# A change to a kernel

A Trainium2 kernel in Tile for eight cores. Each change is traced through the code before it is run; then its result is given, and at the end why.

## The inputs

From the reference program:

~~~python
kernel_name = 'mk_vit_tower_d1_tok_img4096_r4_60071d'
~~~

The reference program's inputs, by name, type and shape, before any split over the cores:

~~~text
x: bfloat16 [16, 128, 64, 2]
L0_tok_log_dt: bfloat16 [128]
L0_tok_B: bfloat16 [128, 64, 2]
L0_tok_inv_A_real: bfloat16 [128, 64]
L0_tok_A_imag: bfloat16 [128, 64]
L0_attn_wq: bfloat16 [4096, 1024]
L0_attn_wk: bfloat16 [1024, 1024]
L0_attn_wv: bfloat16 [1024, 1024]
L0_attn_wo: bfloat16 [1024, 4096]
L0_ffn_W: bfloat16 [1024, 1024]
L0_ffn_bias: bfloat16 [1024]
L0_ffn_A: bfloat16 [16, 16, 1024]
L0_ffn_Bf: bfloat16 [16, 1024, 16]
L0_ffn_coeffs: bfloat16 [16]
L0_ffn_scales: bfloat16 [16]
~~~

## The kernel

This version passes the check below. Parts that the changes do not touch are left out, as marked.

~~~python
# ... lines 1 to 4 stand in the diff
BF = mybir.dt.bfloat16
ACT = mybir.ActivationFunctionType
ALU = mybir.AluOpType
AX = mybir.AxisListType
R8 = ("core_a", "core_b", "hbm")
GROUPS = [list(range(8))]
MAGIC = 12582912.0
def input_shard_spec():
    return {
        "x": (None, R8, None, None),
        "L0_tok_log_dt": (R8,),
        "L0_tok_B": (R8, None, None),
        "L0_tok_inv_A_real": (R8, None),
        "L0_tok_A_imag": (R8, None),
        "L0_attn_wq": (R8, None),
        "L0_attn_wk": (R8, None),
        "L0_attn_wv": (R8, None),
        "L0_attn_wo": (R8, None),
        "L0_ffn_W": (R8, None),
        "L0_ffn_Bf": (None, R8, None),
    }
def _consts():
    import ml_dtypes
    p = np.arange(128)
    half = (p >= 64).astype(np.float64)
    inv = 1.0 / 10000.0 ** (np.arange(0, 128, 2, dtype=np.float64) / 128)
    ang = np.arange(128)[None, :] * inv[p % 64][:, None]
    cos = np.cos(ang)
    sin = np.sin(ang) * np.where(p < 64, -1.0, 1.0)[:, None]
    mask = np.where(np.arange(128)[None, :] <= p[:, None], 0.0, -1e30)
    f = np.zeros((128, 128 + 128 + 128 + 128 + 16 + 8), np.float32)
    f[:, 0:128] = np.arange(128)[None, :]
    f[:, 128:256] = cos
    f[:, 256:384] = sin
    f[:, 384:512] = mask
    f[:, 512:520] = 128.0 * np.arange(8)[None, :]
    f[:, 520:528] = 128.0 * np.arange(8)[None, :]
    k = 528
    f[:, k + 0] = np.where(half, 0.5, 0.25)
    f[:, k + 1] = np.where(half, 0.0, 0.25)
    f[:, k + 2] = np.where(half, 0.75, 0.0)
    f[:, k + 3] = np.where(half, 0.0, -1.0)
    f[:, k + 4] = np.where(half, 1.0, 0.0)
    f[:, k + 5] = 1e-5
    f[:, k + 6] = 0.25
    f[:, k + 7] = 1.0
    b = np.zeros((128, 256), np.float32)
    b[:, 0:128] = np.eye(128)
    b[:, 128:256] = 1.0 / 1024
# ... lines 54 to 59 stand in the diff
    cf_d = nc.inline_tensor(cf_np, name="cst_f")
    cb_d = nc.inline_tensor(cb_np, name="cst_b")
    with tc.sbuf_pool(name="const", bufs=1) as cp, tc.sbuf_pool(
        name="work", bufs=2
    ) as wp, tc.sbuf_pool(name="nat", bufs=3) as np_, tc.psum_pool(name="mm", bufs=4) as pmm, tc.psum_pool(
        name="sc", bufs=2
    ) as psc, tc.psum_pool(name="tr", bufs=2) as ptr:
        cf = cp.tile([128, 536], F32, name="cf")
        cb = cp.tile([128, 256], BF, name="cb")
        ident = cb[:, 0:128]
        ones = cb[:, 128:256]
        iota = cf[:, 0:128]
        K = 528
        wv_all = cp.tile([128, 8, 8, 128], BF, name="wv_all")
        wk_all = cp.tile([128, 8, 8, 128], BF, name="wk_all")
        wq_all = [cp.tile([128, 8, 8, 128], BF, name=f"wq_all{j}") for j in range(4)]
        wo_all = [cp.tile([128, 8, 8, 128], BF, name=f"wo_all{j}") for j in range(2)]
        xT = cp.tile([128, 8, 2, 8, 16], BF, name="xT")
        shared = [wv_all, wk_all, *wq_all, *wo_all, xT]
        prm_b = cp.tile([16, 320], BF, name="prm_b")
        ld_b = cp.tile([128, 16], BF, name="ld_b")
        xn = cp.tile([128, 2, 128], BF, name="xn")
        nc.sync.dma_start(out=cf[:], in_=cf_d[:, :])
        nc.scalar.dma_start(out=cb[:], in_=cb_d[:, :])
        nc.scalar.dma_start(out=ld_b[:], in_=ins["L0_tok_log_dt"][:].partition_broadcast(128))
        nc.sync.dma_start(out=prm_b[:, 0:64], in_=ins["L0_tok_inv_A_real"][:, :])
        nc.sync.dma_start(out=prm_b[:, 64:128], in_=ins["L0_tok_A_imag"][:, :])
        nc.sync.dma_start(out=prm_b[:, 128:256], in_=ins["L0_tok_B"][:, :, :].rearrange("h n r -> h (n r)"))
        nc.scalar.dma_start(
            out=xn[:],
            in_=ins["x"][:, :, :, :].rearrange("(t c) h n r -> (c h) t (n r)", t=2)
            if False
            else ins["x"][:, :, :, :].rearrange("c h n r -> (c h) (n r)").rearrange("(t p) f -> p t f", p=128),
        )
        nat = {}
        def load_nat(name, ap):
            t = np_.tile([128, 1024], BF, name="nat")
            nc.sync.dma_start(out=t[:], in_=ap)
            nat[name] = t
        bias_b = cp.tile([128, 1024], BF, name="bias_b")
        early = tc.sbuf_pool(name="early", bufs=1)
        ep = early.__enter__()
        dt = cp.tile([128, 16], F32, name="dt")
        S.activation(dt[:], ld_b[:], ACT.Exp)
        pt = psc.tile([128, 512], F32, name="sc")
        prm = ep.tile([128, 4, 16], F32, name="prm")
        srcs = [
            prm_b[:, 0:64],
            prm_b[:, 64:128],
            prm_b[:, 128:256].rearrange("h (n r) -> h n r", r=2)[:, :, 0],
            prm_b[:, 128:256].rearrange("h (n r) -> h n r", r=2)[:, :, 1],
        ]
        dup = ep.tile([16, 4, 2, 64], BF, name="dup")
        for i, s in enumerate(srcs):
            V.tensor_copy(dup[:, i, :, :], s.unsqueeze(1).to_broadcast([16, 2, 64]))
        for i in range(4):
            T.matmul(
                pt[:, i * 16 : (i + 1) * 16],
                lhsT=dup[:, i, :, :].rearrange("h a n -> h (a n)"),
                rhs=ident[0:16, 0:16],
                start=True,
                stop=True,
            )
        V.tensor_copy(prm[:].rearrange("p a h -> p (a h)"), pt[:, 0:64])
        ai, Br, Bi = prm[:, 1, :], prm[:, 2, :], prm[:, 3, :]
        sm = ep.tile([128, 24, 16], F32, name="sm")
        def s_(i):
            return sm[:, i, :]
        ar, dar, f0, E, t0, t1, rden = (s_(i) for i in range(7))
        S.activation(ar, prm[:, 0, :], ACT.Exp)
        V.tensor_scalar(ar, ar, -1.0, None, op0=ALU.mult)
        V.tensor_tensor(dar, ar, dt[:], op=ALU.mult)
        V.tensor_tensor(t0, ai, dt[:], op=ALU.mult)
        V.tensor_scalar(t0, t0, 1.0 / (2 * math.pi), None, op0=ALU.mult)
        V.tensor_scalar(t1, t0, MAGIC, MAGIC, op0=ALU.add, op1=ALU.subtract)
        V.tensor_tensor(f0, t0, t1, op=ALU.subtract)
        ph = ep.tile([128, 16, 128], F32, name="ph")
        pu = ep.tile([128, 16, 128], F32, name="pu")
        V.tensor_tensor(
            ph[:],
            f0.unsqueeze(2).to_broadcast([128, 16, 128]),
            iota.unsqueeze(1).to_broadcast([128, 16, 128]),
            op=ALU.mult,
        )
        V.tensor_scalar(pu[:], ph[:], cf[:, K : K + 1], MAGIC, op0=ALU.add, op1=ALU.add)
        V.scalar_tensor_tensor(
# ... lines 146 to 149 left out
            op0=ALU.subtract,
            op1=ALU.subtract,
# ... lines 152 to 154 left out
        V.tensor_tensor(
            pa[:, :, 0:16],
            f0.unsqueeze(2).to_broadcast([128, 16, 16]),
            cf[:, 512:528].unsqueeze(1).to_broadcast([128, 16, 16]),
            op=ALU.mult,
        )
        V.tensor_scalar(pa[:, :, 0:8], pa[:, :, 0:8], 0.25, None, op0=ALU.add)
        V.tensor_scalar(pa[:, :, 16], f0, cf[:, K + 1 : K + 2], None, op0=ALU.add)
        V.tensor_scalar(pa[:, :, 17], f0, cf[:, K + 2 : K + 3], None, op0=ALU.add)
        V.tensor_scalar(pau[:], pa[:], MAGIC, MAGIC, op0=ALU.add, op1=ALU.subtract)
        V.tensor_tensor(pa[:], pa[:], pau[:], op=ALU.subtract)
        mb = ep.tile([128, 16, 128], BF, name="mb")
        for h in range(16):
            S.activation(mb[:, h, :], iota, ACT.Exp, scale=dar[:, h : h + 1])
        ma = ep.tile([128, 16, 8], F32, name="ma")
        V.tensor_tensor(
            ma[:],
            dar.unsqueeze(2).to_broadcast([128, 16, 8]),
            cf[:, 512:520].unsqueeze(1).to_broadcast([128, 16, 8]),
            op=ALU.mult,
        )
        S.activation(ma[:], ma[:], ACT.Exp)
        S.activation(E, dar, ACT.Exp)
        vb = ep.tile([128, 16, 128], BF, name="vb")
        ph2pi = s_(20)[:, 0:1]
        V.tensor_scalar(ph2pi, cf[:, K : K + 1], 2 * math.pi, None, op0=ALU.mult)
        S.activation(pa[:], pa[:], ACT.Sin, scale=2 * math.pi)
        S.activation(vb[:], ph[:], ACT.Sin, scale=-2 * math.pi, bias=ph2pi)
        V.tensor_tensor(vb[:], vb[:], mb[:], op=ALU.mult)
        X1, X2, U1, U2, G1, G2 = (s_(i) for i in range(7, 13))
        V.tensor_tensor(X1, E, pa[:, :, 16], op=ALU.mult)
        V.tensor_scalar(X1, X1, cf[:, K + 3 : K + 4], None, op0=ALU.add)
        V.tensor_tensor(X2, E, pa[:, :, 17], op=ALU.mult)
        V.tensor_scalar(X2, X2, cf[:, K + 4 : K + 5], None, op0=ALU.add)
        V.tensor_tensor(t0, ar, ar, op=ALU.mult)
        V.tensor_tensor(t1, ai, ai, op=ALU.mult)
        V.tensor_tensor(t0, t0, t1, op=ALU.add)
        V.reciprocal(rden, t0)
        V.tensor_scalar(rden, rden, 2.0, None, op0=ALU.mult)
        def lin(o, a, p, b, q, op):
            V.tensor_tensor(t0, a, p, op=ALU.mult)
            V.tensor_tensor(t1, b, q, op=ALU.mult)
            V.tensor_tensor(o, t0, t1, op=op)
        lin(U1, X1, ar, X2, ai, ALU.add)
        lin(U2, X1, ai, X2, ar, ALU.subtract)
        V.tensor_tensor(U1, U1, rden, op=ALU.mult)
        V.tensor_tensor(U2, U2, rden, op=ALU.mult)
        lin(G1, Br, U1, Bi, U2, ALU.add)
        lin(G2, Br, U2, Bi, U1, ALU.subtract)
        W1 = cp.tile([128, 16, 8], BF, name="W1")
        W2 = cp.tile([128, 16, 8], BF, name="W2")
        wa = ep.tile([128, 4, 16, 8], F32, name="wa")
        ca, sa = pa[:, :, 0:8], pa[:, :, 8:16]
        g1b = G1.unsqueeze(2).to_broadcast([128, 16, 8])
        g2b = G2.unsqueeze(2).to_broadcast([128, 16, 8])
        V.tensor_tensor(wa[:, 0], g1b, ca, op=ALU.mult)
        V.tensor_tensor(wa[:, 1], g2b, sa, op=ALU.mult)
        V.tensor_tensor(wa[:, 2], g2b, ca, op=ALU.mult)
        V.tensor_tensor(wa[:, 3], g1b, sa, op=ALU.mult)
        V.tensor_tensor(wa[:, 0], wa[:, 0], wa[:, 1], op=ALU.add)
        V.tensor_tensor(wa[:, 2], wa[:, 2], wa[:, 3], op=ALU.subtract)
        V.tensor_tensor(W1[:], wa[:, 0], ma[:], op=ALU.mult)
        V.tensor_tensor(W2[:], wa[:, 2], ma[:], op=ALU.mult)
        xri = ep.tile([128, 2, 16, 16], BF, name="xri")
        xd = ep.tile([128, 2, 2, 2, 64], BF, name="xd")
        for t in range(2):
            for r in range(2):
                V.tensor_copy(
                    xd[:, t, r, :, :],
                    xn[:, t, :].rearrange("p (n r) -> p n r", r=2)[:, :, r].unsqueeze(1).to_broadcast([128, 2, 64]),
                )
        px = psc.tile([128, 512], F32, name="sc")
        for t in range(2):
            for r in range(2):
                T.matmul(
                    px[:, (r * 2 + t) * 128 : (r * 2 + t + 1) * 128],
                    lhsT=xd[:, t, r, :, :].rearrange("p a n -> p (a n)"),
                    rhs=ident,
                    start=True,
                    stop=True,
                )
        S.activation(
            xri[:].rearrange("p r h c -> p r c h"),
            px[:].rearrange("p (r c h) -> p r c h", r=2, c=16),
            ACT.Copy,
        )
        P12 = ep.tile([128, 2, 16, 8, 16], BF, name="P12", tag="pu")
        P1, P2 = P12[:, 0], P12[:, 1]
        for P, r, W in ((P1, 0, W1), (P2, 1, W2)):
            for a in range(2):
                hs = slice(a * 8, a * 8 + 8)
                V.tensor_tensor(
                    P[:, hs],
                    xri[:, r, hs].unsqueeze(2).to_broadcast([128, 8, 8, 16]),
                    W[:, hs].unsqueeze(3).to_broadcast([128, 8, 8, 16]),
                    op=ALU.mult,
                )
        for a in range(2):
            hs = slice(a * 8, a * 8 + 8)
            V.tensor_tensor(P1[:, hs], P1[:, hs], P2[:, hs], op=ALU.add)
        xs = ep.tile([128, 16, 8, 16], BF, name="xs")
        for q in range(4):
            pk = pmm.tile([128, 512], F32, name="mm")
            for i in range(4):
                h = q * 4 + i
                T.matmul(
                    pk[:, i * 128 : (i + 1) * 128],
                    lhsT=vb[:, h, :],
                    rhs=P1[:, h].rearrange("p a c -> p (a c)"),
                    start=True,
                    stop=True,
                )
            o = xs[:, :, :, q * 4 : q * 4 + 4]
            i_ = pk[:].rearrange("p (h a c) -> p c a h", h=4, a=8)
            if q % 2:
                V.tensor_copy(o, i_)
            else:
                S.activation(o, i_, ACT.Copy)
        def prep(name, centre, alt):
            w = nat[name]
            dst = np_.tile([128, 1024], BF, name="snd")
            if centre:
                nm = wp.tile([128, 1], F32, name="nmean")
                V.tensor_reduce(nm[:], w[:], axis=AX.X, op=ALU.add)
                V.tensor_scalar(nm[:], nm[:], -1.0 / 1024, None, op0=ALU.mult)
                V.tensor_scalar(w[:], w[:], nm[:], None, op0=ALU.add)
            p = ptr.tile([128, 1024], BF, name="tr")
            for a in range(8):
                T.transpose(p[:, a * 128 : (a + 1) * 128], w[:, a * 128 : (a + 1) * 128], ident)
            if alt:
                V.tensor_copy(dst[:], p[:])
# ... lines 286 to 352 stand in the diff
        V.tensor_tensor(mean[:], mean[:], mean[:], op=ALU.mult)
# ... lines 354 to 359 stand in the diff
            T.matmul(
                prt[:, c : c + 1],
                lhsT=rstd[0:1, c * 128 : (c + 1) * 128],
                rhs=cf[0:1, K + 7 : K + 8],
                start=True,
# ... lines 365 to 589 stand in the diff
~~~

## The check

Each version is built for the chip and then run in the instruction-level simulator with its race detector on. The run must end, and the outputs must be finite and agree with the reference within bounds. A version can fail by a data race, a semaphore race, a deadlock, NaN or inf, wrong values, a read of memory that it has not written, or a refusal by the build. The simulator fills memory that was never written with NaN and refuses most reads of bytes that still belong to an earlier tile. Tile gives a tile its slot at its first write; tiles of one tag take their slots in the order in which the code first writes them, while other ready work may be reordered; a deadlock over slots is found when the kernel is built.

## Change 1, to the kernel above

~~~diff
--- before.py
+++ after.py
@@ -1,4 +1,5 @@
 import math
+from contextlib import ExitStack
 import numpy as np
 from concourse import mybir
 F32 = mybir.dt.float32
@@ -54,6 +55,7 @@
     return f, b.astype(ml_dtypes.bfloat16)
 def kernel(tc, ins, outs):
     nc = tc.nc
+    ctx = ExitStack()
     V, S, G, T = nc.vector, nc.scalar, nc.gpsimd, nc.tensor
     out = outs[0]
     cf_np, cb_np = _consts()
@@ -286,67 +288,94 @@
             else:
                 S.activation(dst[:], p[:], ACT.Copy)
             return dst
-        sems = []
         def ag(cc, k, dst, src):
             inc = cc.remote_dma_broadcast_einops(
                 dst[:].rearrange("p r a o -> p r (a o)"), src[:], remote_sem=cc.sems[k], repeat="R p f -> S p R f"
             )
-            sems.append((cc.sems[k], inc, dst))
+            cc.wait_inc(cc.sems[k], inc, acquire=[dst[:]])
         with tc.collective(replica_groups=GROUPS, shared_outs=[t[:] for t in shared], sems=9) as cc:
+            load_nat("wk", ins["L0_attn_wk"][:, :])
             load_nat("wv", ins["L0_attn_wv"][:, :])
-            load_nat("wk", ins["L0_attn_wk"][:, :])
-            ag(cc, 0, wv_all, prep("wv", True, 0))
+            ag(cc, 0, wk_all, prep("wk", True, 1))
             inc = cc.remote_dma_broadcast_einops(
                 xT[:].rearrange("p r c a h -> p r (c a h)"),
                 xs[:].rearrange("p (s c) a h -> p s (c a h)", s=8),
                 remote_sem=cc.sems[1],
                 rearrange="R p s f -> s p R f",
             )
-            sems.append((cc.sems[1], inc, xT))
-            ag(cc, 2, wk_all, prep("wk", True, 1))
+            cc.wait_inc(cc.sems[1], inc, acquire=[xT[:]])
+            ag(cc, 2, wv_all, prep("wv", True, 0))
             for j in range(4):
                 load_nat(f"wq{j}", ins["L0_attn_wq"][j * 128 : (j + 1) * 128, :])
                 ag(cc, 3 + j, wq_all[j], prep(f"wq{j}", True, j % 2))
             for j in range(2):
                 load_nat(f"wo{j}", ins["L0_attn_wo"][:, j * 1024 : (j + 1) * 1024])
                 ag(cc, 7 + j, wo_all[j], prep(f"wo{j}", False, j % 2))
-            for sem, inc, dst in sems:
-                cc.wait_inc(sem, inc, acquire=[dst[:]])
         early.__exit__(None, None, None)
         late = tc.sbuf_pool(name="late", bufs=1)
         lp = late.__enter__()
-        latew = tc.sbuf_pool(name="latew", bufs=2)
-        lw = latew.__enter__()
+        lw = ctx.enter_context(tc.sbuf_pool(name="latew", bufs=2))
+        l3 = ctx.enter_context(tc.sbuf_pool(name="late3", bufs=3))
+        ET = mybir.EngineType
+        ctx.enter_context(tc.manual_schedule(engines={ET.PE, ET.Activation, ET.DVE, ET.Pool}))
+        A_n = lp.tile([128, 2, 1024], BF, name="A_n")
+        nc.sync.dma_start(out=A_n[:], in_=ins["L0_ffn_A"][:, :, :].rearrange("(t e) r d -> (e r) t d", t=2))
+        Bf_n = lp.tile([128, 16, 16], BF, name="Bf_n")
+        nc.sync.dma_start(out=Bf_n[:], in_=ins["L0_ffn_Bf"][:, :, :].rearrange("e o r -> o e r"))
+        wer = lp.tile([128, 4], BF, name="wer")
+        for t in range(2):
+            for i, nm in enumerate(("L0_ffn_coeffs", "L0_ffn_scales")):
+                nc.sync.dma_start(
+                    out=wer[:, 2 * i + t : 2 * i + t + 1],
+                    in_=ins[nm][8 * t : 8 * t + 8].unsqueeze(1).to_broadcast([8, 16]).unsqueeze(2),
+                )
+        nc.sync.dma_start(out=bias_b[:], in_=ins["L0_ffn_bias"][:].partition_broadcast(128))
+        for nm, ap in (
+            ("wo2", ins["L0_attn_wo"][:, 2048:3072]),
+            ("wo3", ins["L0_attn_wo"][:, 3072:4096]),
+            ("ww", ins["L0_ffn_W"][:, :]),
+        ):
+            load_nat(nm, ap)
         xc = cp.tile([128, 8, 2, 8, 16], BF, name="xc")
-        for c in range(2):
-            V.tensor_copy(xc[:, :, c], xT[:, :, c].rearrange("p r a h -> p a r h"))
-        xsq = lp.tile([128, 8, 256], BF, name="xsq", tag="hN")
         xcf = xc[:].rearrange("p a c r h -> p a (c r h)")
+        xsq = lp.tile([128, 8, 256], BF, name="xsq")
+        V.tensor_copy(xc[:, :, 0], xT[:, :, 0].rearrange("p r a h -> p a r h"))
+        S.activation(xc[:, :, 1], xT[:, :, 1].rearrange("p r a h -> p a r h"), ACT.Copy)
         V.tensor_tensor(xsq[:], xcf, xcf, op=ALU.mult)
-        pst = psc.tile([128, 512], F32, name="sc")
-        def xtok(t, a, c=None):
-            if t is xsq:
-                return t[:, a, :]
-            if c is None:
-                return xcf[:, a, :]
-            return xcf[:, a, c * 128 : (c + 1) * 128]
-        Vt = cp.tile([128, 2, 1024], BF, name="Vt")
-        pvs = []
-        for c in range(2):
-            for q in range(2):
-                p = pmm.tile([128, 512], F32, name="mm")
+        cosr = cp.tile([128, 2, 128], F32, name="cosr")
+        sinr = cp.tile([128, 2, 128], BF, name="sinr")
+        cos2 = cosr[:].rearrange("p c s -> p (c s)").unsqueeze(1).to_broadcast([128, 2, 256])
+        sin2 = sinr[:].rearrange("p c s -> p (c s)").unsqueeze(1).to_broadcast([128, 2, 256])
+        def two(ap):
+            return ap.rearrange("p (k t) -> p k t", k=2)
+        def project(w, g0, direct=False):
+            p = pmm.tile([128, 512], F32, name="mm")
+            for i in range(2):
                 for a in range(8):
                     T.matmul(
-                        p[:],
-                        lhsT=xtok(xc, a, c),
-                        rhs=wv_all[:, q * 4 : q * 4 + 4, a, :],
+                        p[:, i * 256 : (i + 1) * 256],
+                        lhsT=w[:, g0 + i, a, :],
+                        rhs=xT[:, :, :, a, :].rearrange("p r c h -> p c r h") if direct else xcf[:, a, :],
                         start=a == 0,
                         stop=a == 7,
                     )
-                pvs.append((c, q, p))
-        for i, src in enumerate((xc, xsq)):
+            return p
+        def rope(dst, p):
+            qs = lw.tile([128, 512], BF, name="qs")
+            S.activation(qs[0:64, :], p[64:128, :], ACT.Copy)
+            S.activation(qs[64:128, :], p[0:64, :], ACT.Copy)
+            m1 = lw.tile([128, 512], BF, name="m1")
+            V.tensor_tensor(two(m1[:]), two(p[:]), cos2, op=ALU.mult)
+            V.tensor_tensor(two(qs[:]), two(qs[:]), sin2, op=ALU.mult)
+            G.tensor_tensor(dst, qs[:], m1[:], op=ALU.add)
+        Kt = cp.tile([128, 8, 256], BF, name="Kt")
+        def kdst(g):
+            return Kt[:, g : g + 2, :].rearrange("p g t -> p (g t)")
+        pk = [project(wk_all, 0, True), project(wk_all, 2, True)]
+        pst = psc.tile([128, 512], F32, name="sc")
+        for i, src in enumerate((xcf, xsq)):
             for a in range(8):
-                T.matmul(pst[:, i * 256 : (i + 1) * 256], lhsT=ones, rhs=xtok(src, a), start=a == 0, stop=a == 7)
+                T.matmul(pst[:, i * 256 : (i + 1) * 256], lhsT=ones, rhs=src[:, a, :], start=a == 0, stop=a == 7)
         rstd = cp.tile([128, 256], F32, name="rstd")
         mean = cp.tile([128, 256], F32, name="mean")
         V.tensor_copy(mean[:], pst[:, 0:256])
@@ -354,6 +383,15 @@
         V.tensor_tensor(rstd[:], pst[:, 256:512], mean[:], op=ALU.subtract)
         S.activation(rstd[:], rstd[:], ACT.Ln, bias=cf[:, K + 5 : K + 6])
         S.activation(rstd[:], rstd[:], ACT.Exp, scale=-0.5)
+        V.tensor_tensor(
+            cosr[:], rstd[:].rearrange("p (c s) -> p c s", c=2),
+            cf[:, 128:256].unsqueeze(1).to_broadcast([128, 2, 128]), op=ALU.mult,
+        )
+        V.tensor_tensor(
+            sinr[:], rstd[:].rearrange("p (c s) -> p c s", c=2),
+            cf[:, 256:384].unsqueeze(1).to_broadcast([128, 2, 128]), op=ALU.mult,
+        )
+        pk += [project(wk_all, 4), project(wk_all, 6)]
         rT = cp.tile([128, 2], F32, name="rT")
         prt = psc.tile([128, 512], F32, name="sc")
         for c in range(2):
@@ -365,225 +403,269 @@
                 stop=True,
             )
         V.tensor_copy(rT[:], prt[:, 0:2])
-        cosr = cp.tile([128, 2, 128], F32, name="cosr")
-        sinr = cp.tile([128, 2, 128], BF, name="sinr")
-        V.tensor_tensor(
-            cosr[:], rstd[:].rearrange("p (c s) -> p c s", c=2),
-            cf[:, 128:256].unsqueeze(1).to_broadcast([128, 2, 128]), op=ALU.mult,
-        )
-        V.tensor_tensor(
-            sinr[:], rstd[:].rearrange("p (c s) -> p c s", c=2),
-            cf[:, 256:384].unsqueeze(1).to_broadcast([128, 2, 128]), op=ALU.mult,
-        )
-        for c, q, p in pvs:
-            S.activation(Vt[:, c, q * 512 : (q + 1) * 512], p[:], ACT.Copy, scale=rT[:, c : c + 1])
-        def rope(dst, p):
-            qs = lw.tile([128, 512], BF, name="qs")
-            S.activation(qs[0:64, :], p[64:128, :], ACT.Copy)
-            S.activation(qs[64:128, :], p[0:64, :], ACT.Copy)
-            m1 = lw.tile([128, 512], BF, name="m1")
-            V.tensor_tensor(
-                m1[:].rearrange("p (k t) -> p k t", k=2),
-                p[:].rearrange("p (k t) -> p k t", k=2),
-                cosr[:].rearrange("p c s -> p (c s)").unsqueeze(1).to_broadcast([128, 2, 256]),
-                op=ALU.mult,
-            )
-            V.tensor_tensor(
-                qs[:].rearrange("p (k t) -> p k t", k=2),
-                qs[:].rearrange("p (k t) -> p k t", k=2),
-                sinr[:].rearrange("p c s -> p (c s)").unsqueeze(1).to_broadcast([128, 2, 256]),
-                op=ALU.mult,
-            )
-            V.tensor_tensor(dst, qs[:], m1[:], op=ALU.add)
-        def project(dst, w, g0):
-            p = pmm.tile([128, 512], F32, name="mm")
-            for i in range(2):
+        for i in range(4):
+            rope(kdst(2 * i), pk[i])
+        Vt = cp.tile([128, 2, 1024], BF, name="Vt")
+        for c in range(2):
+            for q in range(2):
+                p = pmm.tile([128, 512], F32, name="mm")
                 for a in range(8):
                     T.matmul(
-                        p[:, i * 256 : (i + 1) * 256],
-                        lhsT=w[:, g0 + i, a, :],
-                        rhs=xtok(xc, a),
+                        p[:],
+                        lhsT=xcf[:, a, c * 128 : (c + 1) * 128],
+                        rhs=wv_all[:, q * 4 : q * 4 + 4, a, :],
                         start=a == 0,
                         stop=a == 7,
                     )
-            rope(dst, p)
-        Kt = cp.tile([128, 8, 256], BF, name="Kt")
-        for g in range(0, 8, 2):
-            project(Kt[:, g : g + 2, :].rearrange("p g t -> p (g t)"), wk_all, g)
+                S.activation(Vt[:, c, q * 512 : (q + 1) * 512], p[:], ACT.Copy, scale=rT[:, c : c + 1])
         attnT = lp.tile([128, 8, 4, 256], BF, name="attnT")
         scl = 1.0 / math.sqrt(128.0)
-        def attend(j, g0, c, Q):
+        units = [(j, g) for j in range(4) for g in (0, 2, 4, 6)]
+        N = len(units)
+        pq, Qs, PR, SU, PT, PO = {}, {}, {}, {}, {}, {}
+        def proj(u):
+            j, g = units[u]
+            pq[u] = project(wq_all[j], g)
+        def ropeq(u):
+            Qs[u] = l3.tile([128, 512], BF, name="Q")
+            rope(Qs[u][:], pq.pop(u))
+        def blk(i, c):
+            return slice(i * 256 + c * 128, i * 256 + c * 128 + 128)
+        IC = [(i, c) for i in range(2) for c in range(2)]
+        def scores(u):
+            j, g = units[u]
             ps = psc.tile([128, 512], F32, name="sc")
-            for i in range(4):
+            Q = Qs.pop(u)
+            for i, c in IC:
                 T.matmul(
-                    ps[:, i * 128 : (i + 1) * 128],
-                    lhsT=Q[:, i, c * 128 : (c + 1) * 128],
-                    rhs=Kt[:, g0 + i, c * 128 : (c + 1) * 128],
+                    ps[:, blk(i, c)],
+                    lhsT=Q[:, blk(i, c)],
+                    rhs=Kt[:, g + i, c * 128 : (c + 1) * 128],
                     start=True,
                     stop=True,
                 )
-            s = lw.tile([128, 4, 128], F32, name="s")
-            V.tensor_tensor(
-                s[:],
-                ps[:].rearrange("p (i k) -> p i k", i=4),
-                cf[:, 384:512].unsqueeze(1).to_broadcast([128, 4, 128]),
-                op=ALU.add,
-            )
-            mx = wp.tile([128, 4], F32, name="mx")
-            V.tensor_reduce(mx[:], s[:], axis=AX.X, op=ALU.max)
-            V.tensor_scalar(mx[:], mx[:], -scl, None, op0=ALU.mult)
-            pr = lw.tile([128, 4, 128], BF, name="pr")
-            sums = wp.tile([128, 4], F32, name="sums")
-            for i in range(4):
+            return ps
+        def softmax(u, ps):
+            s = lw.tile([128, 512], F32, name="s")
+            mx = l3.tile([128, 4], F32, name="mx")
+            pr = l3.tile([128, 512], BF, name="pr")
+            su = l3.tile([128, 4], F32, name="su")
+            for n, (i, c) in enumerate(IC):
+                V.tensor_tensor_reduce(
+                    out=s[:, blk(i, c)],
+                    in0=ps[:, blk(i, c)],
+                    in1=cf[:, 384:512],
+                    scale=-scl,
+                    scalar=3.0e38,
+                    op0=ALU.add,
+                    op1=ALU.min,
+                    accum_out=mx[:, n : n + 1],
+                )
+            for n, (i, c) in enumerate(IC):
                 S.activation(
-                    pr[:, i, :], s[:, i, :], ACT.Exp, scale=scl, bias=mx[:, i : i + 1], accum_out=sums[:, i : i + 1]
-                )
-            V.reciprocal(sums[:], sums[:])
-            for i in range(4):
-                V.tensor_scalar(pr[:, i, :], pr[:, i, :], sums[:, i : i + 1], None, op0=ALU.mult)
+                    pr[:, blk(i, c)], s[:, blk(i, c)], ACT.Exp, scale=-1.0, bias=mx[:, n : n + 1],
+                    accum_out=su[:, n : n + 1],
+                )
+            PR[u], SU[u] = pr, su
+        def normalise(u):
+            su = SU.pop(u)
+            V.reciprocal(su[:], su[:])
+            for n, (i, c) in enumerate(IC):
+                b = PR[u][:, blk(i, c)]
+                V.tensor_scalar(b, b, su[:, n : n + 1], None, op0=ALU.mult)
+        def transpose(u):
             pT = ptr.tile([128, 1024], BF, name="tr")
-            for i in range(4):
-                T.transpose(pT[:, i * 128 : (i + 1) * 128], pr[:, i, :], ident)
-            prT = lw.tile([128, 512], BF, name="prT")
-            V.tensor_copy(prT[:], pT[:, 0:512])
+            pr = PR.pop(u)
+            for i, c in IC:
+                T.transpose(pT[:, blk(i, c)], pr[:, blk(i, c)], ident)
+            PT[u] = lw.tile([128, 512], BF, name="prT")
+            V.tensor_copy(PT[u][:], pT[:, 0:512])
+        def pv(u):
+            j, g = units[u]
             po = psc.tile([128, 512], F32, name="sc")
-            for i in range(4):
-                g = g0 + i
+            pT = PT.pop(u)
+            for i, c in IC:
                 T.matmul(
-                    po[:, i * 128 : (i + 1) * 128],
-                    lhsT=Vt[:, c, g * 128 : (g + 1) * 128],
-                    rhs=prT[:, i * 128 : (i + 1) * 128],
+                    po[:, blk(i, c)],
+                    lhsT=Vt[:, c, (g + i) * 128 : (g + i + 1) * 128],
+                    rhs=pT[:, blk(i, c)],
                     start=True,
                     stop=True,
                 )
-            S.activation(
-                attnT[:, g0 : g0 + 4, j, c * 128 : (c + 1) * 128],
-                po[:].rearrange("p (i q) -> p i q", i=4),
-                ACT.Copy,
-            )
-        def second():
-            A_n = lp.tile([128, 2, 1024], BF, name="A_n")
-            nc.sync.dma_start(out=A_n[:], in_=ins["L0_ffn_A"][:, :, :].rearrange("(t e) r d -> (e r) t d", t=2))
-            Bf_n = lp.tile([128, 16, 16], BF, name="Bf_n")
-            nc.sync.dma_start(out=Bf_n[:], in_=ins["L0_ffn_Bf"][:, :, :].rearrange("e o r -> o e r"))
-            wer = lp.tile([128, 4], BF, name="wer")
-            for t in range(2):
-                for i, nm in enumerate(("L0_ffn_coeffs", "L0_ffn_scales")):
-                    nc.sync.dma_start(
-                        out=wer[:, 2 * i + t : 2 * i + t + 1],
-                        in_=ins[nm][8 * t : 8 * t + 8].unsqueeze(1).to_broadcast([8, 16]).unsqueeze(2),
-                    )
-            nc.sync.dma_start(out=bias_b[:], in_=ins["L0_ffn_bias"][:].partition_broadcast(128))
+            PO[u] = po
+        def out_copy(u):
+            j, g = units[u]
+            S.activation(attnT[:, g : g + 2, j, :], two(PO.pop(u)[:]), ACT.Copy)
+        cc3 = {}
+        def open2():
             for j in (2, 3):
                 wo_all.append(cp.tile([128, 8, 8, 128], BF, name=f"wo_all{j}", tag=("wv_all", "wk_all")[j - 2]))
-            ww_all = cp.tile([128, 8, 8, 128], BF, name="ww_all", tag="wq_all0")
-            with tc.collective(
-                replica_groups=GROUPS, shared_outs=[wo_all[2][:], wo_all[3][:], ww_all[:]], sems=3
-            ) as cc:
-                sems.clear()
-                for j in (2, 3):
-                    load_nat(f"wo{j}", ins["L0_attn_wo"][:, j * 1024 : (j + 1) * 1024])
-                    ag(cc, j - 2, wo_all[j], prep(f"wo{j}", False, j % 2))
-                load_nat("ww", ins["L0_ffn_W"][:, :])
-                wern = lp.tile([128, 2], F32, name="wern")
-                V.tensor_tensor(wern[:], wer[:, 0:2], wer[:, 2:4], op=ALU.mult)
-                BwT = lp.tile([128, 2, 128], BF, name="BwT")
-                for t in range(2):
-                    p = ptr.tile([128, 1024], BF, name="tr")
-                    T.transpose(p[:, 0:128], Bf_n[:, 8 * t : 8 * t + 8, :].rearrange("o e r -> o (e r)"), ident)
-                    V.tensor_scalar(BwT[:, t, :], p[:, 0:128], wern[:, t : t + 1], None, op0=ALU.mult)
-                s_ww = np_.tile([128, 1024], BF, name="snd")
-                for q in range(2):
-                    p = psc.tile([128, 512], F32, name="sc")
-                    for i in range(4):
-                        a = q * 4 + i
-                        o = p[:, i * 128 : (i + 1) * 128]
-                        T.matmul(o, lhsT=nat["ww"][:, a * 128 : (a + 1) * 128], rhs=ident, start=True, stop=False)
-                        for t in range(2):
-                            T.matmul(
-                                o, lhsT=A_n[:, t, a * 128 : (a + 1) * 128], rhs=BwT[:, t, :], start=False, stop=t == 1
-                            )
-                    V.tensor_copy(s_ww[:, q * 512 : (q + 1) * 512], p[:])
-                ag(cc, 2, ww_all, s_ww)
-                for sem, inc, dst in sems:
-                    cc.wait_inc(sem, inc, acquire=[dst[:]])
-            return ww_all
-        for j in range(4):
-            if j == 1:
-                ww_all = second()
-            for g0 in (0, 4):
-                Q = lw.tile([128, 4, 256], BF, name="Q")
-                for i in (0, 2):
-                    project(Q[:, i : i + 2, :].rearrange("p g t -> p (g t)"), wq_all[j], g0 + i)
-                for c in range(2):
-                    attend(j, g0, c, Q)
-        hN = lp.tile([128, 2, 1024], BF, name="hN", tag="hN")
-        for c in range(2):
+            cc3["ww"] = cp.tile([128, 8, 8, 128], BF, name="ww_all", tag="wq_all0")
+            cc3["cm"] = tc.collective(
+                replica_groups=GROUPS, shared_outs=[wo_all[2][:], wo_all[3][:], cc3["ww"][:]], sems=3
+            )
+            cc3["cc"] = cc3["cm"].__enter__()
+        def wo_piece(j):
+            ag(cc3["cc"], j - 2, wo_all[j], prep(f"wo{j}", False, j % 2))
+        BwT = lp.tile([128, 2, 128], BF, name="BwT")
+        def lora():
+            wern = lp.tile([128, 2], F32, name="wern")
+            V.tensor_tensor(wern[:], wer[:, 0:2], wer[:, 2:4], op=ALU.mult)
+            for t in range(2):
+                p = ptr.tile([128, 1024], BF, name="tr")
+                T.transpose(p[:, 0:128], Bf_n[:, 8 * t : 8 * t + 8, :].rearrange("o e r -> o (e r)"), ident)
+                V.tensor_scalar(BwT[:, t, :], p[:, 0:128], wern[:, t : t + 1], None, op0=ALU.mult)
+        def ww_piece():
+            s_ww = np_.tile([128, 1024], BF, name="snd")
+            for q in range(2):
+                p = psc.tile([128, 512], F32, name="sc")
+                for i in range(4):
+                    a = q * 4 + i
+                    o = p[:, i * 128 : (i + 1) * 128]
+                    T.matmul(o, lhsT=nat["ww"][:, a * 128 : (a + 1) * 128], rhs=ident, start=True, stop=False)
+                    for t in range(2):
+                        T.matmul(o, lhsT=A_n[:, t, a * 128 : (a + 1) * 128], rhs=BwT[:, t, :], start=False, stop=t == 1)
+                V.tensor_copy(s_ww[:, q * 512 : (q + 1) * 512], p[:])
+            ag(cc3["cc"], 2, cc3["ww"], s_ww)
+            cc3["cm"].__exit__(None, None, None)
+        pw = {}
+        CH = [(jj, g) for jj in range(4) for g in range(8)]
+        def wo_mm(c, q, n):
+            if n == 0:
+                pw[c, q] = pmm.tile([128, 512], F32, name="mm")
+            jj, g = CH[n]
+            T.matmul(
+                pw[c, q][:],
+                lhsT=attnT[:, g, jj, c * 128 : (c + 1) * 128],
+                rhs=wo_all[g // 2][:, q * 4 : q * 4 + 4, (g % 2) * 4 + jj, :],
+                start=n == 0,
+                stop=False,
+            )
+        def residual(c, q):
+            for i in range(4):
+                a = q * 4 + i
+                T.matmul(
+                    pw[c, q][:, i * 128 : (i + 1) * 128],
+                    lhsT=xcf[:, a, c * 128 : (c + 1) * 128],
+                    rhs=ident,
+                    start=False,
+                    stop=i == 3,
+                )
+        early_wo = [(0, q, n) for q in range(2) for n in range(24)]
+        def fill(k):
+            for _ in range(min(k, len(early_wo))):
+                wo_mm(*early_wo.pop(0))
+        proj(0)
+        proj(1)
+        ropeq(0)
+        proj(2)
+        ropeq(1)
+        for u in range(N + 3):
+            if u < N:
+                ps = scores(u)
+            if 0 <= u - 2 < N:
+                transpose(u - 2)
+            if 0 <= u - 3 < N:
+                out_copy(u - 3)
+            if u + 2 < N:
+                ropeq(u + 2)
+            if u < N:
+                softmax(u, ps)
+            if 0 <= u - 1 < N:
+                normalise(u - 1)
+            if u + 3 < N:
+                proj(u + 3)
+            else:
+                fill(8 if u < N else 12)
+            if u == 2:
+                open2()
+                wo_piece(2)
+            elif u == 4:
+                wo_piece(3)
+            elif u == 5:
+                lora()
+            elif u == 6:
+                ww_piece()
+            if 0 <= u - 2 < N:
+                pv(u - 2)
+        ww_all = cc3["ww"]
+        fill(99)
+        for q in range(2):
+            for n in range(24, 32):
+                wo_mm(0, q, n)
+            residual(0, q)
+        tail = cp.tile([128, 8192], BF, name="tail", tag="wq_all3")
+        x2a = lp.tile([128, 2, 1024], BF, name="x2a", tag="A_n")
+        og = [cp.tile([128, 8, 1024], BF, name=f"og{c}", tag=f"wq_all{c + 1}") for c in range(2)]
+        st, mv, rs, h2b = {}, {}, {}, {}
+        def stats(c, q):
+            if q == 0:
+                st[c] = wp.tile([128, 2, 6], F32, name="st")
+            V.bn_stats(st[c][:, q, :], pw[c, q][:])
+        def norm2(c):
+            mv = wp.tile([128, 2], F32, name="mv")
+            V.bn_aggr(mv[:], st[c][:])
+            rs = wp.tile([128, 1], F32, name="rs")
+            S.activation(rs[:], mv[:, 1:2], ACT.Ln, bias=cf[:, K + 5 : K + 6])
+            S.activation(rs[:], rs[:], ACT.Exp, scale=-0.5)
+            for q in range(2):
+                V.tensor_scalar(
+                    x2a[:, c, q * 512 : (q + 1) * 512], pw[c, q][:], mv[:, 0:1], rs[:],
+                    op0=ALU.subtract, op1=ALU.mult,
+                )
+            h2b[c] = tail[:, c * 2048 : (c + 1) * 2048].bitcast(F32)
+            for q in range(2):
+                qs = slice(q * 512, q * 512 + 512)
+                V.tensor_tensor(h2b[c][:, qs], pw[c, q][:], bias_b[:, qs], op=ALU.add)
+        def x2t(c):
             p = ptr.tile([128, 1024], BF, name="tr")
             for a in range(8):
-                T.transpose(p[:, a * 128 : (a + 1) * 128], xtok(xc, a, c), ident)
-            V.tensor_copy(hN[:, c, :], p[:])
-        if True:
-            tail = cp.tile([128, 8192], BF, name="tail", tag="wq_all3")
-            x2a = lp.tile([128, 2, 1024], BF, name="x2a", tag="A_n")
-            og = [cp.tile([128, 8, 1024], BF, name=f"og{c}", tag=f"wq_all{c + 1}") for c in range(2)]
-            with tc.collective(replica_groups=GROUPS, shared_outs=[o[:] for o in og], sems=2) as cc2:
-                for c in range(2):
-                    h2 = tail[:, c * 2048 : (c + 1) * 2048].bitcast(F32)
-                    for q in range(2):
-                        p = pmm.tile([128, 512], F32, name="mm")
-                        n = 0
-                        for half in range(4):
-                            for i in range(8):
-                                chunk = half * 8 + i
-                                T.matmul(
-                                    p[:],
-                                    lhsT=attnT[:, chunk // 4, chunk % 4, c * 128 : (c + 1) * 128],
-                                    rhs=wo_all[half][:, q * 4 : q * 4 + 4, i, :],
-                                    start=n == 0,
-                                    stop=n == 31,
-                                )
-                                n += 1
-                        V.tensor_tensor(
-                            h2[:, q * 512 : (q + 1) * 512], p[:], hN[:, c, q * 512 : (q + 1) * 512], op=ALU.add
-                        )
-                    st = wp.tile([128, 2, 6], F32, name="st")
-                    mv = wp.tile([128, 2], F32, name="mv")
-                    for q in range(2):
-                        V.bn_stats(st[:, q, :], h2[:, q * 512 : (q + 1) * 512])
-                    V.bn_aggr(mv[:], st[:])
-                    rs = wp.tile([128, 1], F32, name="rs")
-                    S.activation(rs[:], mv[:, 1:2], ACT.Ln, bias=cf[:, K + 5 : K + 6])
-                    S.activation(rs[:], rs[:], ACT.Exp, scale=-0.5)
-                    x2 = x2a[:, c, :]
-                    V.tensor_scalar(x2, h2, mv[:, 0:1], rs[:], op0=ALU.subtract, op1=ALU.mult)
-                    V.tensor_tensor(h2, h2, bias_b[:], op=ALU.add)
-                    p = ptr.tile([128, 1024], BF, name="tr")
-                    for a in range(8):
-                        T.transpose(p[:, a * 128 : (a + 1) * 128], x2[:, a * 128 : (a + 1) * 128], ident)
-                    x2T = tail[:, 4096 + c * 1024 : 5120 + c * 1024].rearrange("p (a t) -> p a t", a=8)
-                    S.activation(tail[:, 4096 + c * 1024 : 5120 + c * 1024], p[:], ACT.Copy)
-                    os_ = tail[:, 6144 + c * 1024 : 7168 + c * 1024]
-                    for q in range(2):
-                        p = pmm.tile([128, 512], F32, name="mm")
-                        for a in range(8):
-                            T.matmul(
-                                p[:],
-                                lhsT=x2T[:, a, :],
-                                rhs=ww_all[:, q * 4 : q * 4 + 4, a, :],
-                                start=a == 0,
-                                stop=a == 7,
-                            )
-                        V.tensor_tensor(
-                            os_[:, q * 512 : (q + 1) * 512], p[:], h2[:, q * 512 : (q + 1) * 512], op=ALU.add
-                        )
-                    inc = cc2.remote_dma_broadcast_einops(
-                        og[c][:], os_, remote_sem=cc2.sems[c], repeat="R p f -> S p R f"
-                    )
-                    cc2.wait_inc(cc2.sems[c], inc, acquire=[og[c][:]])
-                    eng = nc.sync if c == 0 else nc.scalar
-                    eng.dma_start(
-                        out=out[:, :, :].rearrange("(r c) t d -> c t r d", c=2)[c], in_=og[c][:]
-                    )
-        latew.__exit__(None, None, None)
+                T.transpose(p[:, a * 128 : (a + 1) * 128], x2a[:, c, a * 128 : (a + 1) * 128], ident)
+            for q in range(2):
+                b = 4096 + c * 1024 + q * 512
+                S.activation(tail[:, b : b + 512], p[:, q * 512 : (q + 1) * 512], ACT.Copy)
+        def ffn(c, q):
+            x2T = tail[:, 4096 + c * 1024 : 5120 + c * 1024].rearrange("p (a t) -> p a t", a=8)
+            os_ = tail[:, 6144 + c * 1024 + q * 512 : 6656 + c * 1024 + q * 512]
+            p = psc.tile([128, 512], F32, name="sc")
+            for a in range(8):
+                T.matmul(
+                    p[:], lhsT=x2T[:, a, :], rhs=ww_all[:, q * 4 : q * 4 + 4, a, :], start=a == 0, stop=a == 7
+                )
+            V.tensor_tensor(os_, p[:], h2b[c][:, q * 512 : (q + 1) * 512], op=ALU.add)
+            return os_
+        engs = [nc.sync, nc.scalar]
+        with tc.collective(replica_groups=GROUPS, shared_outs=[o[:] for o in og], sems=4) as cc2:
+            def send(c, q, os_):
+                k = c * 2 + q
+                qs = slice(q * 512, q * 512 + 512)
+                inc = cc2.remote_dma_broadcast_einops(
+                    og[c][:, :, qs], os_, remote_sem=cc2.sems[k], repeat="R p f -> S p R f"
+                )
+                cc2.wait_inc(cc2.sems[k], inc, acquire=[og[c][:, :, qs]])
+                engs[k % 2].dma_start(
+                    out=out[:, :, qs].rearrange("(r c) t d -> c t r d", c=2)[c], in_=og[c][:, :, qs]
+                )
+            stats(0, 0)
+            stats(0, 1)
+            for n in range(32):
+                wo_mm(1, 0, n)
+            residual(1, 0)
+            norm2(0)
+            stats(1, 0)
+            x2t(0)
+            for n in range(32):
+                wo_mm(1, 1, n)
+            residual(1, 1)
+            stats(1, 1)
+            o = ffn(0, 0)
+            norm2(1)
+            send(0, 0, o)
+            o = ffn(0, 1)
+            send(0, 1, o)
+            x2t(1)
+            for q in range(2):
+                o = ffn(1, q)
+                send(1, q, o)
+        ctx.close()
         late.__exit__(None, None, None)
~~~

### Trace

1. The hunks in order.
   - `ExitStack` is imported, and `ctx` is created.
   - First collective: wk is sent before wv, semaphores 0 and 2 change payload, and each `wait_inc` follows its send.
   - Pools: `latew` moves onto `ctx`, `late3` (3 bufs) is added, and `manual_schedule` covers PE, ACT, DVE and Pool.
   - Late loads (A_n, Bf_n, wer, bias_b, wo2, wo3, ww) move forward; xc is split over DVE and ACT, and `xsq` loses tag `hN`.
   - `project` returns PSUM and can read xT directly; the rope add moves to Pool; Kt comes before Vt.
   - Attention becomes 16 pipelined units using `tensor_tensor_reduce`; the second collective is cut into pieces at u = 2, 4, 5, 6.
   - wo matmuls accumulate in `pw`, with the residual by identity; hN is gone.
   - The tail uses four sends on `sems=4`; `ctx.close()` comes before `late.__exit__`.

2. First collective. Do the semaphores still pair? Index 0 carries wk, 1 xT, 2 wv, 3 to 6 wq, and 7 and 8 wo: nine indices, `sems=9`. Each has one `wait_inc` with its own `inc` and destination. A core waits only after its own send is emitted, and a peer's send does not depend on that wait's later work. No cycle.

3. Space, per partition, small tiles rounded to 32 bytes.
   - Const: 2144 + 512 + 131072 (eight weights) + 4096 (xT) + 640 + 32 + 512 + 2048 + 64 + 512 (W1, W2) + 4096 (xc) + 3072 (rstd, mean, cosr) + 512 + 8192 (Kt, Vt) + 32 = 157536.
   - nat and snd: 12288. Work: 2 × 160 = 320.
   - late: 4096 + 512 + 32 + 4096 + 16384 + 512 + 32 = 25664. latew: 2 × 5120 = 10240. late3: 3 × (1024 + 32 + 1024 + 32) = 6336.
   - Sum 212384. The Trainium skill's SBUF page gives about 208 KiB usable, 212992. It fits by 608 bytes. PSUM is 4 + 2 + 2 banks, all eight, as before.

4. xT read directly. `xT[:, :, :, a, :]` is [128, r 8, c 2, h 16], rearranged to c, r, h: 256 columns. `xcf[:, a, :]` is also c, r, h. The first two K projections therefore have the same column order as the last two. The xT bytes come under semaphore 1, acquired.

5. pmm slots in fixed order. Four K projections fill four slots. Their ropes need cosr, which needs pst and not a fifth mm tile; pst and prt sit in the two sc slots. The four ropes are emitted before Vt, so each Vt tile gets a freed slot. In the loop, at u = 0 `ropeq(2)` precedes `proj(3)`; at u = 12 `proj(15)` is the last, and `ropeq(15)` at u = 13 precedes `fill(8)`. pw takes two slots for c = 0 and then two for c = 1: exactly four.

6. sc slots. Can the loop deadlock? At u, `scores(u)` takes the slot left by `softmax(u-1)`, already emitted on DVE. From u = 3 to 15, `pv(u-2)` takes the one that `out_copy(u-3)` frees, emitted earlier in the same trip; `pv(14)` and `pv(15)` take slots freed by instructions emitted one trip earlier. At u = 6, `ww_piece` adds two tiles between ps(6) and po(4): the first uses po(3)'s slot, freed by `out_copy(3)`; the second uses ps(6)'s, freed by `softmax(6)`; po(4) then follows the first copy into s_ww. All the releasing instructions precede their waiters in code order, so the order has no cycle.

7. Rotating SBUF tiles. Q(u+2) is written at trip u after `scores(u)` is emitted, and the slot it reuses is Q(u-1): three suffice. pr(u) reuses pr(u-3), read by `transpose(u-3)` in the previous trip. su(u) reuses su(u-3), normalised at u-2. prT has two slots and is consumed in its own trip.

8. Softmax. `scale=-scl`, `op0=add`, `op1=min`, start 3.0e38: s = -scl·(ps + mask), mx = the minimum = -scl·max. Exp(-s + mx) = exp(scl·(score - max)). A masked entry is about +8.8e28 in s, finite, and becomes exp of a large negative value, 0. One PSUM and one SBUF input respects the PSUM page's limit of one PSUM tensor input on VectorE. No printed line contradicts the operand names of this call.

9. Index check of attention. `blk(i, c)` is i·256 + c·128; the rope writes Q as (g, c·128 + s), so Q, ps, pr, pT and po agree. `out_copy` stores po as [2, 256] into `attnT[:, g:g+2, j]`. Pool's add takes qs and m1, both SBUF, so the ban on GpSimd in PSUM is met.

10. Early wo matmuls. Does a fill read attnT before it is written? u = 13: n = 0..7, jj = 0, units 0 to 3; `out_copy(10)` is done. u = 14: jj = 1, units to 7. u = 15: jj = 2, units 8 to 11; `out_copy(12)` is already emitted. u = 16 to 18 drain q = 1. jj = 3 waits until after the loop, when `out_copy(15)` was emitted at u = 18. The weight index `g // 2`, `(g % 2) * 4 + jj` gives chunk 4g + jj, the old pairing.

11. Residual in PSUM. The group starts with `start=n == 0` over the whole bank; the four identity matmuls use `start=False` on 128-column pieces whose bits are set, so they add. Only i = 3 has stop; per the Trainium skill's PSUM page, `last_mm` acts like a zero flag. x goes through the PE in bf16, as hN did, and the sum stays fp32.

12. Reused tags in collective two. At u = 2 the readers of wv_all (Vt), wk_all (Kt) and wq_all0 (units 0 to 3; projections 0 to 5 are emitted) all precede `open2`. nat entries wo2, wo3 and ww fill three slots and are read by their own names. `lora` at u = 5 writes BwT before `ww_piece` at u = 6. If a wait sits on an in-order engine, its peers' sends still do not depend on that wait's later work.

13. Tail. tail, og[0] and og[1] take wq_all3, 1 and 2 after the last projections; x2a takes A_n after `ww_piece`. The pw tiles are read by bn_stats, tensor_scalar and the bias add after `residual`. Sends k = 0..3 cover disjoint halves of og, each with its own semaphore, `inc` and acquired slice before the output DMA. The scalar-queue DMA for k = 1 delays `x2t(1)` on ACT, but peers' k = 1 send needs nothing from that. The pools close in the order l3, latew, late: last opened, first closed.

14. Weighing. No fault followed from any step. The riskiest new access is the accumulation into `pw` while attention is running, closed by `out_copy(u - 3)` standing before `fill` and by the slot count of step 5. Residual doubt lies in the builder's view of `tensor_tensor_reduce`, the 608 spare bytes, and collectives under the fixed order. The forecast is a pass.

Verdict before the run: it passes the check (chance of passing: 74 in 100).

### Result

The version passed the check.

## Why change 1 passed

A near version was refused by the build:

~~~text
ValueError: Not enough space for pool "late4" with 4 kb per partition, max_allocated=0 in MemoryType.SB. There was 2.4375 kb per partition left
Pool allocated at kernel.py:354
~~~

From that version to this one:

~~~diff
--- before.py
+++ after.py
@@ -317,5 +317,4 @@
         lw = ctx.enter_context(tc.sbuf_pool(name="latew", bufs=2))
         l3 = ctx.enter_context(tc.sbuf_pool(name="late3", bufs=3))
-        l4 = ctx.enter_context(tc.sbuf_pool(name="late4", bufs=4))
         ET = mybir.EngineType
         ctx.enter_context(tc.manual_schedule(engines={ET.PE, ET.Activation, ET.DVE, ET.Pool}))
@@ -429,5 +428,5 @@
             pq[u] = project(wq_all[j], g)
         def ropeq(u):
-            Qs[u] = l4.tile([128, 512], BF, name="Q")
+            Qs[u] = l3.tile([128, 512], BF, name="Q")
             rope(Qs[u][:], pq.pop(u))
         def blk(i, c):
@@ -480,5 +479,5 @@
             for i, c in IC:
                 T.transpose(pT[:, blk(i, c)], pr[:, blk(i, c)], ident)
-            PT[u] = l3.tile([128, 512], BF, name="prT")
+            PT[u] = lw.tile([128, 512], BF, name="prT")
             V.tensor_copy(PT[u][:], pT[:, 0:512])
         def pv(u):
~~~

The place that could most easily have broken is SBUF space. The near version put Q in its own pool, `l4.tile([128, 512], BF, name="Q")` with `bufs=4`: 4 × 1024 = 4096 bytes per partition. The message says 2.4375 KiB, 2496 bytes, were left, so it fell 1600 bytes short.

This version drops that pool. Q goes to `l3`, three buffers, and prT moves to `lw`, two buffers. `late3` keeps its size, since Q replaces prT at the same 1024 bytes × 3. `latew` grows by 2 × 1024 = 2048. The message's remainder then leaves 2496 − 2048 = 448 bytes. The deciding rule comes from the message: a pool must fit in what earlier pools left.

The smaller rotation is sound. `ropeq(u + 2)` reuses the slot of Q(u−1), whose only reader, `scores(u - 1)`, was emitted one trip earlier. prT is written by `transpose(u - 2)` and read by `pv(u - 2)` in the same trip, so two slots suffice.

The collectives hold as well: each `cc.wait_inc` only declares a count and holds no engine, and later accesses of the acquired buffer wait for it.

On a chip. No chip run of this version is shown, and a pass in the simulator leaves that open.

The trace in hindsight. The forecast was right. Step 3 decided the space question and step 7 the rotation.

Step 3, "It fits by 608 bytes": the message implies 448. The listed tiles do sum to 212384, so 160 bytes separate the 608 from the message's 448; their origin is not printed.

Step 6, "`scores(u)` takes the slot left by `softmax(u-1)`": at u = 0 and 1 it takes the slots of `pst` and `prt`; at u = 2 it takes ps(0)'s slot, and `pv(0)` takes ps(1)'s; at u = 7 it takes the slot of the second `ww_piece` tile, freed by the second copy into `s_ww`. Those readers are still emitted earlier.

Step 10, "u = 16 to 18 drain q = 1": 24 matmuls at 12 a trip finish at u = 17.

The pass settles, for the checker, step 14's doubts over `tensor_tensor_reduce`, space and collective order. Step 12's "If a wait sits on an in-order engine" was a guess; the declaration executes nothing.

To carry over. When a software-pipelined change adds or resizes rotating pools in a nearly full SBUF, add up bytes times buffers for each pool, and check that each reduced buffer count still covers the trips between a tile's write and its last read.
